# A change to a kernel

A Trainium2 kernel in raw Bass. Each change is traced through the code before it is run; then its result is given, and at the end why.

## The inputs

The reference program's inputs, by name, type and shape:

~~~text
x: float32 [1, 256, 512]
ctx_2048: float32 [1, 4096, 512]
L0_xattn_wq: float32 [512, 512]
L0_xattn_bq: float32 [512]
L0_xattn_wkv: float32 [1024, 512]
L0_xattn_bkv: float32 [1024]
L0_xattn_wp: float32 [512, 512]
L0_xattn_bp: float32 [512]
L0_attn_weight_qkv: float32 [3072, 512]
L0_attn_weight_proj: float32 [512, 2048]
L0_ffn_w_gate_up: float32 [4096, 512]
L0_ffn_w_down: float32 [512, 2048]
~~~

## The kernel

This version passes the check below. Parts that the changes do not touch are left out, as marked.

~~~python
from contextlib import ExitStack
import numpy as np
import concourse.bass as bass
from concourse import mybir
F32 = mybir.dt.float32
F32R = mybir.dt.float32r
BF16 = mybir.dt.bfloat16
ALU = mybir.AluOpType
ACT = mybir.ActivationFunctionType
AX = mybir.AxisListType
P = 128
N = 256
NT = N // P
D = 512
KT = D // P
M = 4096
H = 16
DH = D // H
HPG = P // DH
SPLIT_ROWS = 3 * DH
SUM_CHUNKS = (0, 1, 2, 4, 5, 6)
NSUMS = len(SUM_CHUNKS) - 1
SUMS_BEFORE = (-2, -1, 0, None, 1, 1, 2, None)
MAX_ROWS = 2
MT = M // P
CHUNKS = MT // 4
CW = 4 * N
XSCALE = float(DH) ** -0.5
NKV = 4
QPG = 4
HD = 128
SSCALE = float(HD) ** -0.5
MASKED = -3.0e38
BLOCKS = NT * (NT + 1) // 2
MAGIC = 12582912.0
QMAX = 127.0
QMIN_SCALE = 1e-8
EPS = 1e-5
CTX0 = 2
NCTX = M // D
SK = CTX0 + NCTX
SV = SK + 1
SQ0 = SK + 2
FF0 = SQ0 + 2 * NKV
FF_UNITS = 4
NSTREAM = FF0 + 3 * FF_UNITS
class Order:
    def __init__(self, eng, sem):
        self.eng, self.sem, self.base, self.n, self.start = eng, sem, 0, 0, 0
    def step(self, instruction):
        instruction.then_inc(self.sem, 1)
        self.n += 1
        self.eng.wait_ge(self.sem, self.base + self.n)
    def enter(self, done_before, i, steps):
        self.base, self.n, self.steps = done_before + i * steps, 0, steps
    def leave(self, done_before, iterations):
        assert self.n == self.steps, (self.n, self.steps)
        self.base, self.n = done_before + iterations * self.steps, 0
def positive(value):
    return not isinstance(value, int) or value > 0
def wait(eng, sem, value):
    if positive(value):
        eng.wait_ge(sem, value)
def perceiver(nc, x_in, stream, wq_in, wp_in, bias_cols, bias_rows, out):
    with ExitStack() as ctx:
        def sem(name):
            return ctx.enter_context(nc.semaphore(name))
        def sb(name, shape, dt, scope=None):
            return (scope or ctx).enter_context(nc.sbuf_tensor(name, shape, dt))
        kh_dram = nc.dram_tensor("kh_scratch", [D, M], F32, kind="Internal").ap()
        kl_dram = nc.dram_tensor("kl_scratch", [D, M], F32, kind="Internal").ap()
        qh_dram = nc.dram_tensor("qh_scratch", [D, N], F32, kind="Internal").ap()
        ql_dram = nc.dram_tensor("ql_scratch", [D, N], F32, kind="Internal").ap()
        f_ring = [sb(f"f_ring{i}", [P, KT, D], F32) for i in range(2)]
        h_ring = [sb(f"h_ring{i}", [P, KT, D], F32R) for i in range(2)]
        l_ring = [sb(f"l_ring{i}", [P, KT, D], F32R) for i in range(2)]
        x_cur = sb("x_cur", [P, NT, D], F32)
        x_hat = sb("x_hat", [P, NT, D], F32)
        o_all = sb("o_all", [P, NT, D], F32)
        biases = sb("biases", [P, 2 * KT], F32)
        bv_row = sb("bv_row", [P, D], F32)
        swp_row = sb("swp_row", [P, D], F32)
        wp_t = sb("wp_t", [P, KT, D], BF16)
        ident = sb("ident", [P, P], F32)
# ... lines 85 to 92 left out
        tok_s = sb("tok_s", [P, NT], F32)
# ... lines 94 to 108 left out
                wq_t = sb("wq_t", [P, KT, D], BF16, prep)
                ones = sb("ones", [P, P], F32, prep)
                diag = sb("diag", [P, KT, P], F32, prep)
                sx_row = sb("sx_row", [P, N], F32, prep)
                in_q = sb("in_q", [P, NT, D], BF16, prep)
                in_t = sb("in_t", [P, KT, N], BF16, prep)
                w_amax = sb("w_amax", [P, KT], F32, prep)
                w_inv = sb("w_inv", [P, KT], F32, prep)
                wq_s = sb("wq_s", [P, KT], F32, prep)
# ... lines 118 to 167 left out
        ps = ctx.enter_context(nc.psum_tensor("ps", [P, 8, 512], F32))
        def bank(i):
            return ps[:, i, :]
        wkv_raw = v_all[:].rearrange("p h m d -> p (h m d)")[:, 0:2 * KT * D].rearrange(
            "p (w k n) -> p w k n", w=2, k=KT)
# ... lines 173 to 176 left out
        f_loaded = [sem(f"f_loaded{i}") for i in range(3)]
        h_ready, l_ready = sem("h_ready"), sem("l_ready")
        piece_loaded = [sem(f"piece_loaded{kt}") for kt in range(KT)]
        piece_h, piece_l, wv_loaded = sem("piece_h"), sem("piece_l"), sem("wv_loaded")
        x_loaded, rows_loaded, w_loaded = sem("x_loaded"), sem("rows_loaded"), [sem("w_loaded0"), sem("w_loaded1")]
        biases_loaded = sem("biases_loaded")
        w_used = sem("w_used")
        consts_ready = sem("consts_ready")
# ... lines 185 to 187 left out
        quant_ready, tr_done, tr_evac = sem("quant_ready"), sem("tr_done"), sem("tr_evac")
        diag_ready, row_done, row_evac = sem("diag_ready"), sem("row_done"), sem("row_evac")
# ... lines 190 to 219 left out
        def slot(s):
            return s % 2 if s < FF0 else (s - FF0 + 2) % 3
        def uses(s):
            return sum(slot(r) == slot(s) for r in range(CTX0 + 1, s + 1))
        def load(sp, s, which):
            sp.dma_start(f_ring[which][:], stream[s]).then_inc(f_loaded[which], 16)
        def high(act, s, which, loads):
            act.wait_ge(f_loaded[which], 16 * loads)
            nc.scalar.copy(h_ring[which][:], f_ring[which][:]).then_inc(h_ready, 1)
        def low(dve, s, which):
            dve.wait_ge(h_ready, s + 1)
            nc.vector.tensor_tensor(l_ring[which][:], f_ring[which][:], h_ring[which][:].bitcast(F32),
                                    ALU.subtract).then_inc(l_ready, 1)
        def seen_keys(st):
            return slice(st * P, st * P + (st + 1) * P)
        def key_bank(c, g):
            return bank(g if isinstance(c, int) and c == 0 else g % 2)
        def value_bank(c, mt):
            return bank((4 if isinstance(c, int) and c == 0 else 2) + mt % 2)
        def first_pieces(kt):
            return ((wkv_raw[:, 0, kt, :], wkv_h[0][:, kt, :], wkv_l[0][:, kt, :]),
                    (f_ring[0][:, kt, :], h_ring[0][:, kt, :], l_ring[0][:, kt, :]))
        def wait_piece(eng, kt, piece, chunk, n):
            if kt < KT - 1:
                eng.wait_ge(piece, 2 * kt + n)
            else:
                eng.wait_ge(chunk, n)
        def three_pass(out_ap, lh, ll, rh, rl, start, stop):
            nc.tensor.matmul(out_ap, lh, rh, start=start, stop=False)
            nc.tensor.matmul(out_ap, lh, rl, start=False, stop=False)
            return nc.tensor.matmul(out_ap, ll, rh, start=False, stop=stop)
        def row_statistics(order, t):
            order.step(nc.vector.bn_stats(stats[:, t, :], x_cur[:, t, :]))
            order.step(nc.vector.bn_aggr(mean_var[:, t, :], stats[:, t, :]))
            nc.vector.tensor_scalar_add(var_eps[:, t:t + 1], mean_var[:, t, 1:2], EPS).then_inc(var_ready, 1)
        def normalize_rows(dve, nth):
            for t in range(NT):
                dve.wait_ge(rstd_ready, NT * nth + t + 1)
                nc.vector.tensor_scalar(x_hat[:, t, :], x_cur[:, t, :], mean_var[:, t, 0:1], rstd[:, t:t + 1],
                                        ALU.subtract, ALU.mult).then_inc(xhat_ready, 1)
        def quantize(order, values, biggest, scale, inverse, tiles):
            order.step(nc.vector.tensor_reduce(biggest, values, axis=AX.X, op=ALU.max,
                                               apply_absolute_value=True))
            scales(order, biggest, scale, inverse)
            for t in range(tiles):
                order.step(nc.vector.tensor_scalar(values[:, t, :], values[:, t, :], inverse[:, t:t + 1],
                                                   MAGIC, ALU.mult, ALU.add))
            order.step(nc.vector.tensor_scalar(values, values, MAGIC, QMAX, ALU.subtract, ALU.min))
        def scales(order, biggest, scale, inverse):
            order.step(nc.vector.tensor_scalar(scale, biggest, 1.0 / QMAX, QMIN_SCALE, ALU.mult, ALU.max))
            order.step(nc.vector.reciprocal(inverse, scale))
        def quantize_tokens(order, values, tok_q, heads_maxima=None):
            order.step(nc.vector.tensor_reduce(amax[:], values[:] if heads_maxima is None else heads_maxima[:],
                                               axis=AX.X, op=ALU.max, apply_absolute_value=True))
            scales(order, amax[:], tok_s[:], tok_inv[:])
            for t in range(NT):
                order.step(nc.vector.tensor_scalar(values[:, t, :], values[:, t, :], tok_inv[:, t:t + 1],
                                                   MAGIC, ALU.mult, ALU.add))
                order.step(nc.vector.tensor_scalar(values[:, t, :], values[:, t, :], MAGIC, QMAX,
                                                   ALU.subtract, ALU.min))
                nc.vector.tensor_scalar_max(tok_q[:, t, :], values[:, t, :], -QMAX).then_inc(quant_ready, 1)
        def transpose_tokens(t, tok_q):
            to = bank(4 + t).bitcast(BF16).rearrange("p (k n) -> p k n", n=P)
            for kt in range(KT):
                last = nc.tensor.transpose(to[:, kt, :], tok_q[:, t, kt * P:(kt + 1) * P], ident_b[:])
            return last
        def maximum_row_bank():
            return bank(5)[SPLIT_ROWS:SPLIT_ROWS + MAX_ROWS, 0:N]
        def merge_bank():
            return bank(5)
        def maximum_bank(j):
            return bank((6, 4, 6)[j] if j < 3 else 4 + j % 3)
        def is_last(g):
            return isinstance(g, int) and g == NKV - 1
        def is_last_unit(u):
            return isinstance(u, int) and u == FF_UNITS - 1
        def needs_third(u):
            return not isinstance(u, int) or u + 2 < FF_UNITS
        @block.sync
        def _(sp):
            for kt in range(KT):
                sp.dma_start(wkv_raw[:, 0, kt, :], stream[0][:, kt, :]).then_inc(piece_loaded[kt], 16)
                sp.dma_start(f_ring[0][:, kt, :], stream[CTX0][:, kt, :]).then_inc(piece_loaded[kt], 16)
            sp.dma_start(wkv_raw[:, 1], stream[1]).then_inc(wv_loaded, 16)
            load(sp, CTX0 + 1, 1)
            sp.wait_ge(l_ready, CTX0)
            load(sp, CTX0 + 2, 0)
            def load_wp(half):
                sp.wait_ge(w_used, half + 1)
                sp.dma_start((o_all, w_raw)[half][:], wp_in.rearrange("(o p) i -> p o i", p=P)[
                    :, 2 * half:2 * half + 2, :]).then_inc(w_loaded[half], 16)
            def store_q():
                for g in range(KT):
# ... lines 313 to 316 left out
            def load_q(to, done, h):
                for r, src in enumerate((qh_dram, qh_dram, ql_dram)):
                    sp.dma_start(to[r * DH:(r + 1) * DH, :].bitcast(F32), src[bass.ts(h, DH), :]).then_inc(done, 16)
# ... lines 320 to 329 left out
            def context_chunk(i, k):
                c = 2 * i + k
                last = isinstance(i, int) and c == NCTX - 1
                if k == 0 and not (isinstance(i, int) and i == 0):
                    load_k0(i - 1)
                for g in range(KT):
                    if k == 1 and g == 0 and not (isinstance(i, int) and i == 0):
                        sp.wait_ge(k0_loaded, 48 * i)
                    sp.wait_ge(kh_evac, 4 * c + g + 1)
                    sp.dma_start(kh_dram[g * P:(g + 1) * P, bass.ts(c, D)],
                                 kh_buf[:, g, :].bitcast(F32)).then_inc(k_stored[g], 16)
                    sp.wait_ge(kl_evac, 4 * c + g + 1)
                    sp.dma_start(kl_dram[g * P:(g + 1) * P, bass.ts(c, D)],
                                 kl_buf[:, g, :].bitcast(F32)).then_inc(k_stored[g], 16)
                    if isinstance(i, int) and c == 1 and g < 2:
                        load_wp(g)
                    if last and g == 0:
                        load_k0(NCTX // 2 - 1)
                    if g == 1:
                        sp.wait_ge(l_ready, c + 4)
                        load(sp, c + 5, 1 - k)
# ... lines 351 to 367 left out
            def load_v(p, h):
                sp.dma_start(v_head[p][:], v_all[:, h, :, :]).then_inc(vh_loaded[p], 16)
# ... lines 370 to 409 left out
        def _(pool):
            order = Order(pool, pool_order)
            def inverse_roots(nth):
                for t in range(NT):
                    pool.wait_ge(var_ready, NT * nth + t + 1)
                    nc.gpsimd.tensor_tensor(rstd[:, t:t + 1], var_eps[:, t:t + 1], minus_half[:, t:t + 1],
                                            ALU.pow).then_inc(rstd_ready, 1)
            order.step(nc.gpsimd.memset(minus_half[:], -0.5))
            for tile in (ident, ident_b):
                order.step(nc.gpsimd.memset(tile[:], 0.0))
            nc.gpsimd.memset(ones[:], 1.0).then_inc(consts_ready, 1)
            for tile in (ident, ident_b):
                nc.gpsimd.affine_select(out=tile[:], in_=tile[:], compare_op=ALU.not_equal, fill=1.0, base=0,
                                        pattern=[[-1, P]], channel_multiplier=1).then_inc(consts_ready, 1)
            nc.gpsimd.memset(ones_col[:], 1.0).then_inc(ones_set, 1)
            inverse_roots(0)
            pool.wait_ge(ql_ready, KT)
            pool.wait_ge(ones_set, 1)
            nc.gpsimd.memset(k_stack[0][SPLIT_ROWS:P, :].bitcast(F32), 1.0).then_inc(ones_set, 1)
            pool.wait_ge(k_done, KT * NCTX)
            pool.wait_ge(ones_set, 2)
            nc.gpsimd.memset(k_stack[1][SPLIT_ROWS:P, :].bitcast(F32), 1.0).then_inc(ones_set, 1)
            def sum_chunks(h, p):
                for n, c in enumerate(SUM_CHUNKS[1:]):
                    pool.wait_ge(exp_done, 8 * h + c + 1)
                    if n == 0:
                        wait(pool, sums_used, h - 1)
                    else:
                        pool.wait_ge(sums_done, NSUMS * h + n)
                    nc.gpsimd.tensor_tensor(p_sum[:, p, :], p_ring[:, 0, :] if n == 0 else p_sum[:, p, :],
                                            p_ring[:, c % 4, :], ALU.add).then_inc(sums_done, 1)
            for g in range(KT):
                pool.wait_ge(k_stored[g], 32 * NCTX)
            for h in range(2):
                sum_chunks(h, h)
            with pool.Fori(1, H // 2 - 1) as i:
                sum_chunks(2 * i, 0)
                sum_chunks(2 * i + 1, 1)
            sum_chunks(H - 2, 0)
            pool.wait_ge(o_done, NT * H)
            order.step(nc.gpsimd.memset(mask[:], 0.0))
            nc.gpsimd.affine_select(out=mask[:], in_=mask[:], compare_op=ALU.is_ge, fill=MASKED, base=0,
                                    pattern=[[-1, P]], channel_multiplier=1).then_inc(mask_ready, 1)
            inverse_roots(1)
            pool.wait_ge(linl_ready, 4)
            def copy_group(g):
                wait(pool, av_done, 4 * g)
                nc.gpsimd.tensor_copy(vg_h[:], vs_h[:, :, bass.ts(g, HD)].bitcast(F32)).then_inc(vg_ready, 1)
                nc.gpsimd.tensor_copy(vg_l[:], vs_l[:, :, bass.ts(g, HD)].bitcast(F32)).then_inc(vg_ready, 1)
            def low_part(s, w):
                pool.wait_ge(h_ready, s + 1)
                nc.gpsimd.tensor_tensor(l_ring[w][:], f_ring[w][:], h_ring[w][:].bitcast(F32),
                                        ALU.subtract).then_inc(l_ready, 1)
            copy_group(0)
            with pool.Fori(0, NKV - 1) as g:
                low_part(2 * g + SQ0 + 2, 0)
                copy_group(g + 1)
                low_part(2 * g + SQ0 + 3, 1)
            low_part(FF0, 2)
            inverse_roots(2)
        @block.scalar
        def _(act):
            for kt in range(KT):
                act.wait_ge(piece_loaded[kt], 32)
                for raw, h, _ in first_pieces(kt):
                    nc.scalar.copy(h, raw).then_inc(piece_h if kt < KT - 1 else h_ready, 1)
                if kt == 0:
                    act.dma_start(biases[:], bias_cols).then_inc(biases_loaded, 16)
                    act.dma_start(x_cur[:], x_in.rearrange("(t p) d -> p t d", p=P)).then_inc(x_loaded, 16)
            for half in range(2):
                act.dma_start((o_all, w_raw)[half][:], wq_in.rearrange("(o p) i -> p o i", p=P)[
                    :, 2 * half:2 * half + 2, :]).then_inc(w_loaded[half], 16)
            act.dma_start(bv_row[:], bias_rows[:, 0:D]).then_inc(rows_loaded, 16)
            act.dma_start(bp_row[:], bias_rows[:, D:2 * D]).then_inc(rows_loaded, 16)
            act.wait_ge(biases_loaded, 16)
            def evacuate_tokens(transposed_before, tok_t):
                for t in range(NT):
                    act.wait_ge(tr_done, transposed_before + t + 1)
                    nc.scalar.copy(tok_t[:, :, t * P:(t + 1) * P], bank(4 + t).bitcast(BF16).rearrange(
                        "p (k n) -> p k n", n=P)[:, 0:KT, :]).then_inc(tr_evac, 1)
            def evacuate_transposed(count, banks, to):
                act.wait_ge(tr_done, count)
                for i, b in enumerate(banks):
                    per = KT // len(banks)
                    nc.scalar.copy(to[:, per * i:per * (i + 1), :].rearrange("p k n -> p (k n)"),
                                   bank(b).bitcast(BF16)).then_inc(tr_evac, 1)
            def context_chunk(i, k):
                c = 2 * i + k
                first, second = (isinstance(i, int) and c == n for n in range(2))
                if not first:
                    act.wait_ge(v_done, 4 * c)
                    high(act, c + 3, 1 - k, i + 1)
                if first:
                    act.wait_ge(wv_loaded, 16)
                    nc.scalar.copy(wkv_h[1][:], wkv_raw[:, 1]).then_inc(h_ready, 1)
                for g in range(KT):
                    act.wait_ge(k_done, 4 * c + g + 1)
                    wait(act, k_stored[g], 32 * c)
                    nc.scalar.activation(kh_buf[:, g, :], key_bank(c, g), ACT.Identity,
                                         bias=biases[:, KT + g:KT + g + 1]).then_inc(kh_evac, 1)
                if first:
                    high(act, CTX0 + 1, 1, 1)
                if second:
                    evacuate_tokens(0, in_t)
                    evacuate_transposed(3, (5, 6), wq_t)
                for mt in range(4):
                    if second and mt == 3:
                        evacuate_transposed(4, (7, 4), wp_t)
                    act.wait_ge(v_done, 4 * c + mt + 1)
                    nc.scalar.copy(v_all[:, :, 4 * c + mt, :],
                                   value_bank(c, mt).rearrange("p (h d) -> p h d", d=DH)).then_inc(v_evac, 1)
                if second:
                    act.wait_ge(row_done, 1)
                    nc.scalar.copy(swp_row[:], bank(5)).then_inc(row_evac, 1)
                    act.wait_ge(row_done, 2)
                    nc.scalar.copy(sx_row[:], bank(6)[:, 0:N]).then_inc(row_evac, 1)
            context_chunk(0, 0)
            context_chunk(0, 1)
            with act.Fori(1, NCTX // 2) as i:
                context_chunk(i, 0)
                context_chunk(i, 1)
            def evacuate_output(h):
                act.wait_ge(sums_used, h + 1)
                nc.scalar.copy(o_t[:], bank(7)).then_inc(ot_evac, 1)
            def maximum_row(h, p):
                act.wait_ge(mrow_done, h + 1)
                nc.scalar.copy(q_stack[p][SPLIT_ROWS:SPLIT_ROWS + MAX_ROWS, :], maximum_row_bank()).then_inc(mrow_ready, 1)
            def exponentials(h, first=False):
                for c in range(CHUNKS):
                    if c == 2 and not first:
# ... lines 540 to 564 left out
            def flat(ap):
                return ap.rearrange("p a n -> p (a n)")
# ... lines 567 to 575 left out
            def scaled_query(u):
                nc.scalar.activation(flat(qt_h[:, 2 * u:2 * u + 2, :]), bank(4 + u), ACT.Copy,
                                     scale=SSCALE).then_inc(linh_ready, 1)
# ... lines 579 to 599 left out
                def output_high(j):
                    act.wait_ge(av_done, 4 * g + j + 1)
                    nc.scalar.copy(ot_h[:, j, :], bank(3)[:, 0:N]).then_inc(oth_ready, 1)
# ... lines 603 to 662 left out
            def silu(u, v):
                act.wait_ge(gu_done, 4 * u + 2 * v + 1)
                wait(act, hid_ready, 2 * u + v - 1)
                nc.scalar.activation(gate[:, v, :], bank(v), ACT.Silu).then_inc(gate_ready, 1)
# ... lines 667 to 693 left out
        def _(dve):
            order = Order(dve, dve_order)
            for kt in range(KT):
                for n, (raw, h, l) in enumerate(first_pieces(kt)):
                    wait_piece(dve, kt, piece_h, h_ready, n + 1)
                    nc.vector.tensor_tensor(l, raw, h.bitcast(F32), ALU.subtract).then_inc(
                        piece_l if kt < KT - 1 else l_ready, 1)
            dve.wait_ge(biases_loaded, 16)
            def quantize_weight_half(nth, scales):
                half = nth % 2
                raw = (o_all, w_raw)[half]
                dve.wait_ge(w_loaded[half], 16 * (nth // 2 + 1))
                quantize(order, raw[:], w_amax[:, 0:2], scales[:, 2 * half:2 * half + 2], w_inv[:, 0:2], 2)
                nc.vector.tensor_scalar_max(w_q[nth // 2][:, 2 * half:2 * half + 2, :], raw[:], -QMAX).then_inc(w_used, 1)
                dve.wait_ge(w_used, nth + 1)
            def weight_and_token_rows():
                dve.wait_ge(consts_ready, 3)
                for o in range(KT):
                    nc.vector.tensor_scalar(diag[:, o, :], ident[:], wp_s[:, o:o + 1], None,
                                            ALU.mult).then_inc(diag_ready, 1)
                dve.wait_ge(row_done, 1)
                for t in range(NT):
                    nc.vector.tensor_scalar(diag[:, t, :], ident[:], tok_s[:, t:t + 1], None,
                                            ALU.mult).then_inc(diag_ready, 1)
            def split_queries():
                dve.wait_ge(row_evac, 2)
                for g in range(KT):
                    dve.wait_ge(q_done, g // 2 + 1)
                    at = slice((g % 2) * N, (g % 2 + 1) * N)
                    order.step(nc.vector.scalar_tensor_tensor(
                        out=q_f, in0=bank(7 if g < 2 else 4)[:, at], scalar=wq_s[:, g:g + 1], in1=sx_row[:],
                        op0=ALU.mult, op1=ALU.mult))
                    nc.vector.tensor_scalar(qh_buf[:, g, :].bitcast(F32R), q_f, biases[:, g:g + 1], None,
                                            ALU.add).then_inc(qh_ready, 1)
                    dve.wait_ge(qh_ready, g + 1)
                    nc.vector.scalar_tensor_tensor(out=ql_buf[:, g, :].bitcast(F32R), in0=q_f, scalar=biases[:, g:g + 1],
                                                   in1=qh_buf[:, g, :], op0=ALU.add,
                                                   op1=ALU.subtract).then_inc(ql_ready, 1)
                    dve.wait_ge(ql_ready, g + 1)
            def k_low(c, g):
                dve.wait_ge(kh_evac, 4 * c + g + 1)
                nc.vector.scalar_tensor_tensor(out=kl_buf[:, g, :], in0=key_bank(c, g),
                                               scalar=biases[:, KT + g:KT + g + 1],
                                               in1=kh_buf[:, g, :].bitcast(F32), op0=ALU.add,
                                               op1=ALU.subtract).then_inc(kl_evac, 1)
            dve.wait_ge(h_ready, CTX0 + 1)
            nc.vector.tensor_tensor(wkv_l[1][:], wkv_raw[:, 1], wkv_h[1][:].bitcast(F32),
                                    ALU.subtract).then_inc(l_ready, 1)
            for g in range(KT):
                k_low(0, g)
            dve.wait_ge(x_loaded, 16)
            for t in range(NT):
                row_statistics(order, t)
            normalize_rows(dve, 0)
            dve.wait_ge(xhat_ready, NT)
            low(dve, CTX0 + 1, 1)
            quantize_tokens(order, x_hat, in_q)
            quantize_weight_half(0, wq_s)
            k_low(1, 0)
            low(dve, CTX0 + 2, 0)
            k_low(1, 1)
            quantize_weight_half(1, wq_s)
            k_low(1, 2)
            k_low(1, 3)
            for nth in (2, 3):
                quantize_weight_half(nth, wp_s)
            dve.wait_ge(rows_loaded, 32)
            for t in range(NT):
                order.step(nc.vector.tensor_tensor(x_cur[:, t, :], x_cur[:, t, :], bp_row[:], ALU.add))
            weight_and_token_rows()
            split_queries()
            def first_maxima(first, last, mc0=0):
                for j in range(first, last):
                    dve.wait_ge(max_done, 2 * mc0 + j + 1)
                    nc.vector.reduce_max(m_part[:, mc0 + j // NT, j % NT:j % NT + 1], bank(4 + j % 2),
                                         AX.X).then_inc(max_read, 1)
# ... lines 770 to 774 left out
            def context_chunk(i, k):
                c = 2 * i + k
                for g in range(KT):
                    k_low(c, g)
                    if g == 1:
                        low(dve, c + 3, 1 - k)
                if k == 0:
                    first_maxima(0, 4, 2 * i - 2)
# ... lines 783 to 808 left out
            def output_maximum(part, first, last):
                dve.wait_ge(o_done, NT * last)
                order.step(nc.vector.tensor_reduce(a_part[:, :, part], o_all[:, :, first * DH:last * DH], axis=AX.X,
                                                   op=ALU.max, apply_absolute_value=True))
# ... lines 813 to 855 left out
            def flat(ap):
                return ap.rearrange("p a n -> p (a n)")
            def low_of(to, whole, high_part, done):
                nc.vector.tensor_tensor(to, whole, high_part.bitcast(F32), ALU.subtract).then_inc(done, 1)
# ... lines 860 to 889 left out
            def invert(j, g):
                dve.wait_ge(pe_ready, 8 * g + 2 * j + 2)
                wait(dve, pn_ready, 8 * g + 2 * j - 2)
                nc.vector.reciprocal(s_inv[:, j % 2, :], s_sum[:, j % 2, :]).then_inc(inv_ready, 1)
            def group(g):
                first, more = isinstance(g, int) and g == 0, not is_last(g)
                def transposed_low(j):
                    dve.wait_ge(pth_ready, 4 * g + j + 1)
                    low_of(pt_l[:, j % 2, :], bank(2)[:, 0:BLOCKS * P], pt_h[:, j % 2, :], ptl_ready)
                def output_low(j):
                    dve.wait_ge(oth_ready, 4 * g + j + 1)
                    low_of(ot_l[:, j, :], bank(3)[:, 0:N], ot_h[:, j, :], otl_ready)
                def next_query(u):
                    dve.wait_ge(linh_ready, 2 * g + 7 + u)
                    scaled_query_low(u)
# ... lines 905 to 976 left out
        def _(pe):
            def at128(t):
                return slice(t * P, (t + 1) * P)
            def keep_busy(count, to):
                for _ in range(count):
                    nc.tensor.matmul(bank(to)[:, 0:P], ident[:], ident[:], start=True, stop=True)
            def split_chunk(s):
                pe.wait_ge(h_ready, s + 1)
                pe.wait_ge(l_ready, s + 1)
            def transpose_weights(which, banks):
                for kt in range(KT):
                    to = bank(banks[kt // 2]).bitcast(BF16)
                    for ot in range(KT):
                        last = nc.tensor.transpose(to[:, (kt % 2) * D + ot * P:(kt % 2) * D + (ot + 1) * P],
                                                   w_q[which][:, ot, at128(kt)], ident_b[:])
                return last
            def prepare_queries():
                pe.wait_ge(consts_ready, 3)
                for t in range(NT):
                    pe.wait_ge(quant_ready, t + 1)
                    transpose_tokens(t, in_q).then_inc(tr_done, 1)
                pe.wait_ge(w_used, 2)
                pe.wait_ge(tr_evac, NT)
                transpose_weights(0, (5, 6)).then_inc(tr_done, 1)
            def transpose_wp():
                pe.wait_ge(w_used, 4)
                pe.wait_ge(tr_evac, 4)
                transpose_weights(1, (7, 4)).then_inc(tr_done, 1)
            def project_queries():
                pe.wait_ge(diag_ready, KT)
                nc.tensor.matmul(bank(5), ones[:], diag[:].rearrange("p a n -> p (a n)"), start=True,
                                 stop=True).then_inc(row_done, 1)
                pe.wait_ge(diag_ready, KT + NT)
                nc.tensor.matmul(bank(6)[:, 0:N], ones[:], diag[:, 0:NT, :].rearrange("p a n -> p (a n)"),
                                 start=True, stop=True).then_inc(row_done, 1)
                pe.wait_ge(tr_evac, 6)
                for g in range(KT):
                    to = bank(7 if g < 2 else 4)[:, (g % 2) * N:(g % 2 + 1) * N]
                    for kt in range(KT):
                        last = nc.tensor.matmul(to, wq_t[:, kt, at128(g)], in_t[:, kt, :], start=kt == 0,
                                                stop=kt == KT - 1)
                    if g % 2 == 1:
                        last.then_inc(q_done, 1)
            def first_maximum_tile(j, k_at, read):
                wait(pe, max_read, read)
                nc.tensor.matmul(bank(4 + j % 2), q_max[0][0:SPLIT_ROWS, at128(j % NT)],
                                 k_stack[0][0:SPLIT_ROWS, k_at], start=True, stop=True).then_inc(max_done, 1)
            def maxima(h, p, loads, first, last):
                for j in range(first, last):
# ... lines 1026 to 1037 left out
                    nc.tensor.matmul(maximum_bank(j), q_max[p][0:SPLIT_ROWS, at128(j % NT)],
                                     k_stack[p][0:SPLIT_ROWS, j // NT * D:(j // NT + 1) * D],
                                     start=True, stop=True).then_inc(max_done, 1)
            def context_chunk(i, k):
                c = 2 * i + k
                first, second, last_one = (isinstance(i, int) and c == n for n in (0, 1, NCTX - 1))
                if not first:
                    split_chunk(c + CTX0)
                def key_block(g, kt):
                    return three_pass(key_bank(c, g), wkv_h[0][:, kt, at128(g)], wkv_l[0][:, kt, at128(g)],
                                      h_ring[k][:, kt, :], l_ring[k][:, kt, :], kt == 0, kt == KT - 1)
                if first:
                    for kt in range(KT):
                        wait_piece(pe, kt, piece_h, h_ready, 2)
                        wait_piece(pe, kt, piece_l, l_ready, 2)
                        for g in range(KT):
                            last = key_block(g, kt)
                            if kt == KT - 1:
                                last.then_inc(k_done, 1)
                else:
                    for g in range(KT):
                        wait(pe, kl_evac, 4 * c + g - 1)
                        for kt in range(KT):
                            last = key_block(g, kt)
                        last.then_inc(k_done, 1)
                if first:
                    split_chunk(CTX0)
                if second:
                    pe.wait_ge(v_evac, 4)
                    prepare_queries()
                for mt in range(4):
                    if second and mt == 3:
                        transpose_wp()
                    wait(pe, v_evac, 4 * c + mt - 1)
                    for kt in range(KT):
                        last = three_pass(value_bank(c, mt), h_ring[k][:, kt, at128(mt)], l_ring[k][:, kt, at128(mt)],
                                          wkv_h[1][:, kt, :], wkv_l[1][:, kt, :], kt == 0, kt == KT - 1)
                    last.then_inc(v_done, 1)
                    if k == 0 and not first:
                        if mt == 0:
                            pe.wait_ge(qm_loaded[0], 48)
                            pe.wait_ge(k0_loaded, 48 * i)
                            pe.wait_ge(ql_ready, KT)
                        first_maximum_tile(mt, bass.ts(2 * i - 2 + mt // NT, D), 0 if mt < 2 else 4 * i - 5 + mt)
                    if last_one and mt in (1, 2):
                        pe.wait_ge(k0_loaded, 48 * 4)
                        for j in (10 + 2 * mt, 11 + 2 * mt):
                            first_maximum_tile(j, slice(j // NT * D, (j // NT + 1) * D), j - 1)
                    if last_one and mt == 3:
                        maxima(1, 1, 1, 0, 2)
                if k == 1 and not second:
                    pe.wait_ge(max_read, 4 * i)
                if second:
                    project_queries()
            pe.wait_ge(consts_ready, 3)
            keep_busy(10, 7)
            context_chunk(0, 0)
            context_chunk(0, 1)
            with nc.tensor.Fori(1, NCTX // 2 - 1) as i:
# ... lines 1097 to 1139 left out
            def summed_denominators(h, p):
                pe.wait_ge(sums_done, NSUMS * h + NSUMS)
                denominators(p_sum[:, p, :]).then_inc(sums_used, 1)
# ... lines 1143 to 1149 left out
                def next_maxima(start, end):
                    maxima(h + 1, 1 - p, next_loads, start, end)
                def score(c):
                    scores(h, p, loads, c)
                def value(c):
                    values(h, p, loads, c)
# ... lines 1156 to 1307 left out
                def projection(t, j, w, stop=False):
                    return three_pass(bank(6 + t), ot_h[:, j, at128(t)], ot_l[:, j, at128(t)], h_ring[w][:, j, :],
                                      l_ring[w][:, j, :], first and j == 0, stop)
# ... lines 1311 to 1390 left out
def kernel(**inputs):
    import concourse.bacc as bacc
    from concourse.bass_utils import run_bass_kernel_spmd
    def array(name):
        return np.asarray(inputs[name])
    def packed(weight_t):
        return weight_t.reshape(KT, P, D).transpose(1, 0, 2)
# ... lines 1398 to 1403 left out
    def of_groups(first):
        return packed(np.concatenate([qkv[g * group_rows + first:g * group_rows + first + HD]
                                      for g in range(NKV)]).T)
    def gate_and_up(w):
        return packed(np.concatenate([gate_up[w * 2 * P:(w + 1) * 2 * P],
                                      gate_up[FF_UNITS * D + w * 2 * P:FF_UNITS * D + (w + 1) * 2 * P]]).T)
# ... lines 1410 to 1422 left out
    arrays = {
# ... lines 1424 to 1428 left out
        "bias_rows": np.tile(np.concatenate([bkv[D:], array("L0_xattn_bp")]), (P, 1)),
# ... lines 1430 to 1432 left out
    args = [nc.dram_tensor(name, a.shape, mybir.dt.from_np(a.dtype), kind="ExternalInput").ap()
            for name, a in arrays.items()]
    out = nc.dram_tensor("out", (N, D), F32, kind="ExternalOutput").ap()
# ... lines 1436 to 1439 left out
~~~

## The check

Each version is built for the chip and then run in the instruction-level simulator with its race detector on. The run must end, and the outputs must be finite and agree with the reference within bounds. A version can fail by a data race, a semaphore race, a deadlock, NaN or inf, wrong values, a read of memory that it has not written, or a refusal by the build. The simulator fills memory that was never written with NaN and refuses most reads of bytes that still belong to an earlier tile.

## Change 1, to the kernel above

~~~diff
--- before.py
+++ after.py
@@ -177,7 +177,9 @@
         f_loaded = [sem(f"f_loaded{i}") for i in range(3)]
         h_ready, l_ready = sem("h_ready"), sem("l_ready")
         piece_loaded = [sem(f"piece_loaded{kt}") for kt in range(KT)]
-        piece_h, piece_l, wv_loaded = sem("piece_h"), sem("piece_l"), sem("wv_loaded")
+        piece_wh, piece_h, piece_l = sem("piece_wh"), sem("piece_h"), sem("piece_l")
+        wv_loaded = [sem("wv_loaded0"), sem("wv_loaded1")]
+        half_h, half_l = sem("half_h"), sem("half_l")
         x_loaded, rows_loaded, w_loaded = sem("x_loaded"), sem("rows_loaded"), [sem("w_loaded0"), sem("w_loaded1")]
         biases_loaded = sem("biases_loaded")
         w_used = sem("w_used")
@@ -236,14 +238,13 @@
             return bank(g if isinstance(c, int) and c == 0 else g % 2)
         def value_bank(c, mt):
             return bank((4 if isinstance(c, int) and c == 0 else 2) + mt % 2)
-        def first_pieces(kt):
-            return ((wkv_raw[:, 0, kt, :], wkv_h[0][:, kt, :], wkv_l[0][:, kt, :]),
-                    (f_ring[0][:, kt, :], h_ring[0][:, kt, :], l_ring[0][:, kt, :]))
         def wait_piece(eng, kt, piece, chunk, n):
             if kt < KT - 1:
-                eng.wait_ge(piece, 2 * kt + n)
+                eng.wait_ge(piece, n * (kt + 1))
             else:
-                eng.wait_ge(chunk, n)
+                eng.wait_ge(chunk, 2)
+        def half_of(w, half):
+            return w[:, 2 * half:2 * half + 2, :]
         def three_pass(out_ap, lh, ll, rh, rl, start, stop):
             nc.tensor.matmul(out_ap, lh, rh, start=start, stop=False)
             nc.tensor.matmul(out_ap, lh, rl, start=False, stop=False)
@@ -257,13 +258,15 @@
                 dve.wait_ge(rstd_ready, NT * nth + t + 1)
                 nc.vector.tensor_scalar(x_hat[:, t, :], x_cur[:, t, :], mean_var[:, t, 0:1], rstd[:, t:t + 1],
                                         ALU.subtract, ALU.mult).then_inc(xhat_ready, 1)
-        def quantize(order, values, biggest, scale, inverse, tiles):
+        def quantize(order, values, biggest, scale, inverse, tiles, between=None):
             order.step(nc.vector.tensor_reduce(biggest, values, axis=AX.X, op=ALU.max,
                                                apply_absolute_value=True))
             scales(order, biggest, scale, inverse)
             for t in range(tiles):
                 order.step(nc.vector.tensor_scalar(values[:, t, :], values[:, t, :], inverse[:, t:t + 1],
                                                    MAGIC, ALU.mult, ALU.add))
+            if between is not None:
+                between()
             order.step(nc.vector.tensor_scalar(values, values, MAGIC, QMAX, ALU.subtract, ALU.min))
         def scales(order, biggest, scale, inverse):
             order.step(nc.vector.tensor_scalar(scale, biggest, 1.0 / QMAX, QMIN_SCALE, ALU.mult, ALU.max))
@@ -278,8 +281,11 @@
                 order.step(nc.vector.tensor_scalar(values[:, t, :], values[:, t, :], MAGIC, QMAX,
                                                    ALU.subtract, ALU.min))
                 nc.vector.tensor_scalar_max(tok_q[:, t, :], values[:, t, :], -QMAX).then_inc(quant_ready, 1)
+        def token_bank(t, together):
+            at = bank(4 if together else 4 + t).bitcast(BF16).rearrange("p (k n) -> p k n", n=P)
+            return at[:, KT * t:KT * (t + 1), :] if together else at[:, 0:KT, :]
         def transpose_tokens(t, tok_q):
-            to = bank(4 + t).bitcast(BF16).rearrange("p (k n) -> p k n", n=P)
+            to = token_bank(t, tok_q is in_q)
             for kt in range(KT):
                 last = nc.tensor.transpose(to[:, kt, :], tok_q[:, t, kt * P:(kt + 1) * P], ident_b[:])
             return last
@@ -300,7 +306,8 @@
             for kt in range(KT):
                 sp.dma_start(wkv_raw[:, 0, kt, :], stream[0][:, kt, :]).then_inc(piece_loaded[kt], 16)
                 sp.dma_start(f_ring[0][:, kt, :], stream[CTX0][:, kt, :]).then_inc(piece_loaded[kt], 16)
-            sp.dma_start(wkv_raw[:, 1], stream[1]).then_inc(wv_loaded, 16)
+            for half in range(2):
+                sp.dma_start(half_of(wkv_raw[:, 1], half), half_of(stream[1], half)).then_inc(wv_loaded[half], 16)
             load(sp, CTX0 + 1, 1)
             sp.wait_ge(l_ready, CTX0)
             load(sp, CTX0 + 2, 0)
@@ -471,22 +478,27 @@
         def _(act):
             for kt in range(KT):
                 act.wait_ge(piece_loaded[kt], 32)
-                for raw, h, _ in first_pieces(kt):
-                    nc.scalar.copy(h, raw).then_inc(piece_h if kt < KT - 1 else h_ready, 1)
-                if kt == 0:
-                    act.dma_start(biases[:], bias_cols).then_inc(biases_loaded, 16)
-                    act.dma_start(x_cur[:], x_in.rearrange("(t p) d -> p t d", p=P)).then_inc(x_loaded, 16)
+                to_h = nc.scalar.copy(h_ring[0][:, kt, :], f_ring[0][:, kt, :])
+                if kt < KT - 1:
+                    to_h.then_inc(piece_h, 1)
+                else:
+                    to_h.then_inc(h_ready, 2)
+            act.dma_start(biases[:], bias_cols).then_inc(biases_loaded, 16)
+            act.dma_start(x_cur[:], x_in.rearrange("(t p) d -> p t d", p=P)).then_inc(x_loaded, 16)
             for half in range(2):
                 act.dma_start((o_all, w_raw)[half][:], wq_in.rearrange("(o p) i -> p o i", p=P)[
                     :, 2 * half:2 * half + 2, :]).then_inc(w_loaded[half], 16)
             act.dma_start(bv_row[:], bias_rows[:, 0:D]).then_inc(rows_loaded, 16)
             act.dma_start(bp_row[:], bias_rows[:, D:2 * D]).then_inc(rows_loaded, 16)
+            for half in range(2):
+                act.wait_ge(wv_loaded[half], 16)
+                nc.scalar.copy(half_of(wkv_h[1], half), half_of(wkv_raw[:, 1], half)).then_inc(
+                    h_ready if half else half_h, 1)
             act.wait_ge(biases_loaded, 16)
             def evacuate_tokens(transposed_before, tok_t):
                 for t in range(NT):
-                    act.wait_ge(tr_done, transposed_before + t + 1)
-                    nc.scalar.copy(tok_t[:, :, t * P:(t + 1) * P], bank(4 + t).bitcast(BF16).rearrange(
-                        "p (k n) -> p k n", n=P)[:, 0:KT, :]).then_inc(tr_evac, 1)
+                    act.wait_ge(tr_done, transposed_before + (NT if tok_t is in_t else t + 1))
+                    nc.scalar.copy(tok_t[:, :, t * P:(t + 1) * P], token_bank(t, tok_t is in_t)).then_inc(tr_evac, 1)
             def evacuate_transposed(count, banks, to):
                 act.wait_ge(tr_done, count)
                 for i, b in enumerate(banks):
@@ -499,9 +511,6 @@
                 if not first:
                     act.wait_ge(v_done, 4 * c)
                     high(act, c + 3, 1 - k, i + 1)
-                if first:
-                    act.wait_ge(wv_loaded, 16)
-                    nc.scalar.copy(wkv_h[1][:], wkv_raw[:, 1]).then_inc(h_ready, 1)
                 for g in range(KT):
                     act.wait_ge(k_done, 4 * c + g + 1)
                     wait(act, k_stored[g], 32 * c)
@@ -510,19 +519,19 @@
                 if first:
                     high(act, CTX0 + 1, 1, 1)
                 if second:
+                    act.wait_ge(row_done, 1)
+                    nc.scalar.copy(sx_row[:], bank(5)[:, 0:N]).then_inc(row_evac, 1)
                     evacuate_tokens(0, in_t)
-                    evacuate_transposed(3, (5, 6), wq_t)
+                    evacuate_transposed(3, (6, 7), wq_t)
                 for mt in range(4):
                     if second and mt == 3:
-                        evacuate_transposed(4, (7, 4), wp_t)
+                        evacuate_transposed(4, (4, 5), wp_t)
                     act.wait_ge(v_done, 4 * c + mt + 1)
                     nc.scalar.copy(v_all[:, :, 4 * c + mt, :],
                                    value_bank(c, mt).rearrange("p (h d) -> p h d", d=DH)).then_inc(v_evac, 1)
                 if second:
-                    act.wait_ge(row_done, 1)
-                    nc.scalar.copy(swp_row[:], bank(5)).then_inc(row_evac, 1)
                     act.wait_ge(row_done, 2)
-                    nc.scalar.copy(sx_row[:], bank(6)[:, 0:N]).then_inc(row_evac, 1)
+                    nc.scalar.copy(swp_row[:], bank(6)).then_inc(row_evac, 1)
             context_chunk(0, 0)
             context_chunk(0, 1)
             with act.Fori(1, NCTX // 2) as i:
@@ -694,26 +703,36 @@
         def _(dve):
             order = Order(dve, dve_order)
             for kt in range(KT):
-                for n, (raw, h, l) in enumerate(first_pieces(kt)):
-                    wait_piece(dve, kt, piece_h, h_ready, n + 1)
-                    nc.vector.tensor_tensor(l, raw, h.bitcast(F32), ALU.subtract).then_inc(
-                        piece_l if kt < KT - 1 else l_ready, 1)
+                dve.wait_ge(piece_loaded[kt], 32)
+                nc.vector.tensor_copy(wkv_h[0][:, kt, :], wkv_raw[:, 0, kt, :]).then_inc(piece_wh, 1)
+                dve.wait_ge(piece_wh, kt + 1)
+                nc.vector.tensor_tensor(wkv_l[0][:, kt, :], wkv_raw[:, 0, kt, :], wkv_h[0][:, kt, :].bitcast(F32),
+                                        ALU.subtract).then_inc(piece_l if kt < KT - 1 else l_ready, 1)
+                wait_piece(dve, kt, piece_h, h_ready, 1)
+                nc.vector.tensor_tensor(l_ring[0][:, kt, :], f_ring[0][:, kt, :], h_ring[0][:, kt, :].bitcast(F32),
+                                        ALU.subtract).then_inc(piece_l if kt < KT - 1 else l_ready, 1)
+            for half in range(2):
+                dve.wait_ge(h_ready if half else half_h, CTX0 + 1 if half else 1)
+                nc.vector.tensor_tensor(half_of(wkv_l[1], half), half_of(wkv_raw[:, 1], half),
+                                        half_of(wkv_h[1], half).bitcast(F32),
+                                        ALU.subtract).then_inc(l_ready if half else half_l, 1)
             dve.wait_ge(biases_loaded, 16)
-            def quantize_weight_half(nth, scales):
+            def quantize_weight_half(nth, scales, between=None):
                 half = nth % 2
                 raw = (o_all, w_raw)[half]
                 dve.wait_ge(w_loaded[half], 16 * (nth // 2 + 1))
-                quantize(order, raw[:], w_amax[:, 0:2], scales[:, 2 * half:2 * half + 2], w_inv[:, 0:2], 2)
+                quantize(order, raw[:], w_amax[:, 0:2], scales[:, 2 * half:2 * half + 2], w_inv[:, 0:2], 2, between)
                 nc.vector.tensor_scalar_max(w_q[nth // 2][:, 2 * half:2 * half + 2, :], raw[:], -QMAX).then_inc(w_used, 1)
                 dve.wait_ge(w_used, nth + 1)
-            def weight_and_token_rows():
+            def token_row():
                 dve.wait_ge(consts_ready, 3)
+                for t in range(NT):
+                    nc.vector.tensor_scalar(diag[:, t, :], ident[:], tok_s[:, t:t + 1], None,
+                                            ALU.mult).then_inc(diag_ready, 1)
+            def weight_row():
+                dve.wait_ge(row_done, 1)
                 for o in range(KT):
                     nc.vector.tensor_scalar(diag[:, o, :], ident[:], wp_s[:, o:o + 1], None,
-                                            ALU.mult).then_inc(diag_ready, 1)
-                dve.wait_ge(row_done, 1)
-                for t in range(NT):
-                    nc.vector.tensor_scalar(diag[:, t, :], ident[:], tok_s[:, t:t + 1], None,
                                             ALU.mult).then_inc(diag_ready, 1)
             def split_queries():
                 dve.wait_ge(row_evac, 2)
@@ -736,9 +755,6 @@
                                                scalar=biases[:, KT + g:KT + g + 1],
                                                in1=kh_buf[:, g, :].bitcast(F32), op0=ALU.add,
                                                op1=ALU.subtract).then_inc(kl_evac, 1)
-            dve.wait_ge(h_ready, CTX0 + 1)
-            nc.vector.tensor_tensor(wkv_l[1][:], wkv_raw[:, 1], wkv_h[1][:].bitcast(F32),
-                                    ALU.subtract).then_inc(l_ready, 1)
             for g in range(KT):
                 k_low(0, g)
             dve.wait_ge(x_loaded, 16)
@@ -748,19 +764,18 @@
             dve.wait_ge(xhat_ready, NT)
             low(dve, CTX0 + 1, 1)
             quantize_tokens(order, x_hat, in_q)
-            quantize_weight_half(0, wq_s)
-            k_low(1, 0)
+            quantize_weight_half(0, wq_s, between=lambda: k_low(1, 0))
+            token_row()
+            k_low(1, 1)
             low(dve, CTX0 + 2, 0)
-            k_low(1, 1)
-            quantize_weight_half(1, wq_s)
-            k_low(1, 2)
+            quantize_weight_half(1, wq_s, between=lambda: k_low(1, 2))
             k_low(1, 3)
             for nth in (2, 3):
                 quantize_weight_half(nth, wp_s)
             dve.wait_ge(rows_loaded, 32)
             for t in range(NT):
                 order.step(nc.vector.tensor_tensor(x_cur[:, t, :], x_cur[:, t, :], bp_row[:], ALU.add))
-            weight_and_token_rows()
+            weight_row()
             split_queries()
             def first_maxima(first, last, mc0=0):
                 for j in range(first, last):
@@ -991,26 +1006,26 @@
                                                    w_q[which][:, ot, at128(kt)], ident_b[:])
                 return last
             def prepare_queries():
-                pe.wait_ge(consts_ready, 3)
+                pe.wait_ge(diag_ready, NT)
+                nc.tensor.matmul(bank(5)[:, 0:N], ones[:], diag[:, 0:NT, :].rearrange("p a n -> p (a n)"),
+                                 start=True, stop=True).then_inc(row_done, 1)
                 for t in range(NT):
                     pe.wait_ge(quant_ready, t + 1)
                     transpose_tokens(t, in_q).then_inc(tr_done, 1)
                 pe.wait_ge(w_used, 2)
-                pe.wait_ge(tr_evac, NT)
-                transpose_weights(0, (5, 6)).then_inc(tr_done, 1)
+                transpose_weights(0, (6, 7)).then_inc(tr_done, 1)
             def transpose_wp():
                 pe.wait_ge(w_used, 4)
                 pe.wait_ge(tr_evac, 4)
-                transpose_weights(1, (7, 4)).then_inc(tr_done, 1)
+                pe.wait_ge(row_evac, 1)
+                transpose_weights(1, (4, 5)).then_inc(tr_done, 1)
             def project_queries():
-                pe.wait_ge(diag_ready, KT)
-                nc.tensor.matmul(bank(5), ones[:], diag[:].rearrange("p a n -> p (a n)"), start=True,
+                pe.wait_ge(diag_ready, KT + NT)
+                nc.tensor.matmul(bank(6), ones[:], diag[:].rearrange("p a n -> p (a n)"), start=True,
                                  stop=True).then_inc(row_done, 1)
-                pe.wait_ge(diag_ready, KT + NT)
-                nc.tensor.matmul(bank(6)[:, 0:N], ones[:], diag[:, 0:NT, :].rearrange("p a n -> p (a n)"),
-                                 start=True, stop=True).then_inc(row_done, 1)
-                pe.wait_ge(tr_evac, 6)
                 for g in range(KT):
+                    if g == 2:
+                        pe.wait_ge(tr_evac, 6)
                     to = bank(7 if g < 2 else 4)[:, (g % 2) * N:(g % 2 + 1) * N]
                     for kt in range(KT):
                         last = nc.tensor.matmul(to, wq_t[:, kt, at128(g)], in_t[:, kt, :], start=kt == 0,
@@ -1048,10 +1063,17 @@
                                       h_ring[k][:, kt, :], l_ring[k][:, kt, :], kt == 0, kt == KT - 1)
                 if first:
                     for kt in range(KT):
-                        wait_piece(pe, kt, piece_h, h_ready, 2)
+                        pe.wait_ge(piece_wh, kt + 1)
+                        wait_piece(pe, kt, piece_h, h_ready, 1)
+                        for g in range(KT):
+                            nc.tensor.matmul(key_bank(c, g), wkv_h[0][:, kt, at128(g)], h_ring[k][:, kt, :],
+                                             start=kt == 0, stop=False)
                         wait_piece(pe, kt, piece_l, l_ready, 2)
                         for g in range(KT):
-                            last = key_block(g, kt)
+                            nc.tensor.matmul(key_bank(c, g), wkv_l[0][:, kt, at128(g)], h_ring[k][:, kt, :],
+                                             start=False, stop=False)
+                            last = nc.tensor.matmul(key_bank(c, g), wkv_h[0][:, kt, at128(g)], l_ring[k][:, kt, :],
+                                                    start=False, stop=kt == KT - 1)
                             if kt == KT - 1:
                                 last.then_inc(k_done, 1)
                 else:
@@ -1061,7 +1083,8 @@
                             last = key_block(g, kt)
                         last.then_inc(k_done, 1)
                 if first:
-                    split_chunk(CTX0)
+                    pe.wait_ge(half_h, 1)
+                    pe.wait_ge(half_l, 1)
                 if second:
                     pe.wait_ge(v_evac, 4)
                     prepare_queries()
@@ -1070,6 +1093,8 @@
                         transpose_wp()
                     wait(pe, v_evac, 4 * c + mt - 1)
                     for kt in range(KT):
+                        if first and mt == 0 and kt == KT // 2:
+                            split_chunk(CTX0)
                         last = three_pass(value_bank(c, mt), h_ring[k][:, kt, at128(mt)], l_ring[k][:, kt, at128(mt)],
                                           wkv_h[1][:, kt, :], wkv_l[1][:, kt, :], kt == 0, kt == KT - 1)
                     last.then_inc(v_done, 1)
@@ -1090,7 +1115,7 @@
                 if second:
                     project_queries()
             pe.wait_ge(consts_ready, 3)
-            keep_busy(10, 7)
+            keep_busy(7, 7)
             context_chunk(0, 0)
             context_chunk(0, 1)
             with nc.tensor.Fori(1, NCTX // 2 - 1) as i:
~~~

### Trace

1. Hunks in order.
 - Semaphores: adds `piece_wh`, `half_h`, `half_l`; `wv_loaded` becomes a list of two.
 - Helpers: `first_pieces` goes; `wait_piece` counts `n * (kt + 1)`, or 2 on the chunk semaphore; adds `half_of`; `quantize` takes `between`; `token_bank` puts both token tiles in bank 4.
 - SP: `wkv_raw[:, 1]` loads in two halves.
 - ACT: copies only the `f_ring[0]` pieces, last with `then_inc(h_ready, 2)`; `biases` and `x_cur` DMAs later; wv copy in halves before chunk 0; `sx_row` from bank 5 early, `swp_row` from bank 6 late; weight evacuations use (6,7) and (4,5).
 - DVE: makes `wkv_h[0]`; wv low in halves; `token_row` early, `weight_row` late; `k_low(1, 0)` and `k_low(1, 2)` inside quantization.
 - PE: token row first, no `tr_evac` wait before the wq transposes, new banks, split first-chunk passes, half wait, `keep_busy(7, 7)`.

2. Piece counts. ACT gives `piece_h` 1, 2, 3 for kt 0..2, then `h_ready` 2. DVE gives `piece_wh` 1..4, `piece_l` 2, 4, 6, then `l_ready` 1, 2. Consumers at kt=0: `piece_h` >= 1, `piece_l` >= 2; kt=2: 3 and 6; kt=3: `h_ready` >= 2, `l_ready` >= 2. All match. `wkv_h[0][:, kt]` is written by DVE before PE passes `piece_wh` >= kt+1, and DVE itself waits on it before subtracting.

3. Is a compute increment of 2 legal? The Trainium skill's overview says DMA semaphores step by 16 and compute semaphores by 1. Nothing printed shows a refusal of 2 by the builder, and the number itself is consistent: the next ACT increment makes `h_ready` 3, as before. This remains a residual risk, not an established fault.

4. Is `tensor_copy` on DVE a legal rounding copy? Both operands are in SBUF with 4-byte elements. Its output has the type that ACT's copy wrote, and `wkv_l[0]` is computed from the value actually stored, so high plus low still equals raw. The allocation of `wkv_h` is left out, but its uses are the same.

5. First-chunk accumulation. For kt=0, g=0..3 the `wkv_h*h_ring` matmul has start=True into banks 0..3, one group per bank. Then `wkv_l*h_ring` and `wkv_h*l_ring` accumulate with start False. At kt=3 the last has stop=True and increments `k_done`. The Trainium skill's PSUM page says a first_mm clears the bits of its own bank only, so the groups do not disturb each other. The three products are the old ones in another order.

6. Could `f_ring[0]` be overwritten early? SP waits `l_ready` >= 2, the second being the `l_ring[0]` kt=3 subtraction, last DVE reader. DVE had waited `piece_h` 1..3 and `h_ready` 2, so ACT's reads are over.

7. wv halves. `half_of` takes planes 0:2 or 2:4. ACT waits `wv_loaded[half]` >= 16 and gives `half_h` 1, then `h_ready` 3. DVE waits those and gives `half_l` 1, then `l_ready` 3. PE waits both half semaphores, uses kt=0,1, and at mt=0, kt=2 calls `split_chunk(2)`: both >= 3. `wkv_raw` shares bytes with `v_all`; ACT's first `v_all` write waits `v_done` >= 1, which PE gives only after `l_ready` 3 and all `piece_l` waits, so every DVE read of the raw weights is over.

8. Removed waits in the DVE block: `h_ready` >= 3 moved into the half loop. `low(3, 1)` still waits `h_ready` >= 4, from `high(act, 3, 1, 1)` after the four chunk-0 key evacuations, which need only `k_done` 1..4. No cycle.

9. Deadlock inside `between`? `k_low(1, 0)` needs `kh_evac` >= 5, hence `k_done` 5, hence PE past chunk 0 and `kl_evac` >= 3; all earlier. g=2 needs `kl_evac` >= 5, g=3 needs 6. `token_row` needs `consts_ready` 3 only, and `k_low(1, 1)` follows. `low(4, 0)` waits `h_ready` 5, given before chunk-1 key evacuation. `k_low(1, 2)` needs `kh_evac` 7, needing `kl_evac` 5 and `k_stored[2]` 32 from chunk 0's stores. `w_used` 2 then releases both SP's `load_wp(1)` and PE. `k_low(1, 3)` needs `k_done` 8, with `kl_evac` 6 present. No wait points back. `order` steps stay the same in number.

10. PE `prepare_queries`. `diag_ready` >= 2; bank 5 last held a chunk-0 value tile, and `v_evac` >= 4 covers its reader. `ones` is covered by PE's own `consts_ready` 3. Matmul gives `row_done` 1. Transposes: bank 4 as BF16 is 1024 elements, eight planes of 128; t=0 takes 0:4, t=1 takes 4:8. Would ACT read bank 4 while PE writes t=1? ACT waits `tr_done` >= `NT` = 2 for `in_t`, so no collision. `tok_q is in_q` and `tok_t is in_t` agree on both sides.

11. The dropped `tr_evac` wait: wq transposes now go to banks 6 and 7. Bank 6 is unused before and bank 7 held only PE's `keep_busy` output, so no other engine touches them. `tr_done` 3; ACT evacuates to `tr_evac` 4.

12. `transpose_wp` at mt=3: `w_used` >= 4, `tr_evac` >= 4 clears bank 4, `row_evac` >= 1 clears bank 5. ACT has issued `sx_row`, tokens and wq before value tiles, so PE's `v_evac` >= 5 for mt=2 is reachable. `tr_done` 4, `tr_evac` 6.

13. `weight_row` overwrites `diag[:, 0:2]`: it waits `row_done` >= 1, after the token-row matmul read them. `diag_ready` becomes 6 = `KT + NT`. Matmul to bank 6, freed by `tr_evac` 4; `row_done` 2. g=0,1 use bank 7, also freed by 4; `in_t` and `wq_t` are complete by 4; g=2 waits 6 before bank 4. DVE reads bank 7 at `q_done` 1 while PE writes bank 4: different banks. `sx_row` is ready, as `row_evac` >= 2 follows its increment on ACT.

14. Later banks: `first_maximum_tile` uses 4 and 5 after `ql_ready` >= 4. Bank 4's DVE reads end there, bank 5's ACT read ended with `tr_evac` 6. Bank 6's `swp_row` read is before `row_evac` 2, which DVE waited before `ql_ready`. `maxima` is partly left out, but follows that chain.

15. Weighing. Every moved read has a matching wait, counts line up, and no cycle appears. The riskiest new access is the second token transpose in bank 4 beside ACT's evacuation, closed by `tr_done` >= `NT`; next, bank 5's reuse, closed by `pe.wait_ge(row_evac, 1)`. The increment of 2 is the leftover doubt. The forecast is a pass.

Verdict before the run: it passes the check (chance of passing: 86 in 100).

### Result

The version passed the check. It also gave the right result on a Trainium2 chip.

## Why change 1 passed

A near version failed with a data race:

~~~text
PsumBankConflict: PSUM bank conflict (core 0): Activation READ(ps) and the earlier PE WRITE(ps) both use PSUM bank 4, partitions 0-31, and nothing orders them: the earlier instruction is PE instruction #160 and engine Activation is only synchronized with PE instructions through #156.
Prior Instruction I-2759 :  PE Matmult out=[dt.bfloat16@ps_set+4992:[[8192, 128], [1, 128]]] in=[dt.bfloat16@ident_b_set:[[128, 128], [1, 128]], dt.bfloat16@in_q_set+896:[[1024, 128], [1, 128]]] start_tensor_calc=True stop_tensor_calc=True is_transpose=True tile_size=(128, 128) tile_position=(0, 0)  update:S[tr_done]++1
[cut]
~~~

From that version to this one:

~~~diff
--- before.py
+++ after.py
@@ -498,5 +498,5 @@
             def evacuate_tokens(transposed_before, tok_t):
                 for t in range(NT):
-                    act.wait_ge(tr_done, transposed_before + t + 1)
+                    act.wait_ge(tr_done, transposed_before + (NT if tok_t is in_t else t + 1))
                     nc.scalar.copy(tok_t[:, :, t * P:(t + 1) * P], token_bank(t, tok_t is in_t)).then_inc(tr_evac, 1)
             def evacuate_transposed(count, banks, to):
~~~

The easiest break is bank 4. `token_bank` now puts both token tiles there: as BF16 the bank has 8 planes of 128, t=0 in planes 0 to 3 and t=1 in planes 4 to 7. PE writes them one after the other and raises `tr_done` once per tile. The columns are disjoint, but the Trainium skill's PSUM page counts a collision by bank and 32-partition quadrant, not by address. ACT must therefore not read the first tile while PE transposes the second. The line that prevents it is `act.wait_ge(tr_done, transposed_before + (NT if tok_t is in_t else t + 1))`: for `in_t` it waits for 2 before either copy.

The near version waited for `t + 1`, so 1 for the first copy. Its message names an Activation read and a PE write in bank 4. The write is at `ps_set+4992`; bank 4 starts at BF16 element 4096, so this is plane 7, the last transpose of t=1, with source `in_q_set+896` (512 + 3 * 128). Activation is synchronized through PE #156, four transposes before #160, so likely only through the end of t=0. With separate banks `bank(4 + t)`, as in the first kernel, the wait for `t + 1` was enough.

The next PE writer of bank 4 waits for `tr_evac` 4, and bank 5's next writer for `row_evac` 1.

The trace in hindsight. The forecast was right. Step 10 decided it: it asked whether ACT could read bank 4 while PE writes t=1 and closed that with `tr_done` >= `NT`, the very wait the near version lacked. Step 3 left open whether `then_inc(h_ready, 2)` on a compute instruction is accepted; the build and simulator took it, and the chip run, which is separate evidence, gave the right result. Step 4 rested on left-out allocation lines for `wkv_h`, and step 14 partly on the left-out lines of `maxima`; the pass agrees with both but does not show those lines.

To carry over. When two PSUM tiles that had separate banks are packed into one and share a 32-partition quadrant, check that the reader of the first waits for the last write of the second by the other engine, or that the writer of the second waits for that read, even where the columns are disjoint.
